# A change to a kernel

A Trainium2 kernel in raw Bass. Each change is traced through the code before it is run; then its result is given, and at the end why.

## The inputs

From the reference program:

~~~python
kernel_name = 'mk_sandwich_d4_jaxref_r8_53e42c'
~~~

The reference program's inputs, by name, type and shape:

~~~text
L0_attn_x: float32 [2, 1024, 512]
L0_attn_Wq: float32 [512, 16, 32]
L0_attn_bq: float32 [16, 32]
L0_attn_Wk: float32 [512, 16, 1]
L0_attn_bk: float32 [16, 1]
L0_attn_Wv: float32 [512, 16, 1]
L0_attn_bv: float32 [16, 1]
L0_ffn_gate_w: float32 [1792, 512]
L0_ffn_gate_su: float32 [1792, 4]
L0_ffn_gate_sv: float32 [4, 512]
L0_ffn_up_w: float32 [1792, 512]
L0_ffn_up_su: float32 [1792, 4]
L0_ffn_up_sv: float32 [4, 512]
L0_ffn_down_w: float32 [512, 1792]
L0_ffn_down_su: float32 [512, 4]
L0_ffn_down_sv: float32 [4, 1792]
L1_attn_Wqkv: float32 [512, 544]
L1_attn_Wo: float32 [512, 512]
L1_ffn_sign: float32 [512, 512]
L1_ffn_scale: float32 []
L2_attn_in_proj_w: float32 [10304, 512]
L2_attn_conv_weight: float32 [6144, 4]
L2_attn_conv_bias: float32 [6144]
L2_attn_dt_bias: float32 [64]
L2_attn_A_log: float32 [64]
L2_attn_D: float32 [64]
L2_attn_norm_weight: float32 [4096]
L2_attn_out_proj_w: float32 [512, 4096]
L2_ffn_scaling0: float32 [512]
L2_ffn_scaling2: float32 [512]
L2_ffn_scaling4: float32 [512]
L2_ffn_bias: float32 [512]
L2_ffn_w1_bits: int32 [512, 512]
L2_ffn_w3_bits: int32 [512, 512]
L3_attn_Wqkv: float32 [512, 384]
L3_attn_bqkv: float32 [384]
L3_attn_Wo: float32 [128, 512]
L3_attn_bo: float32 [512]
L3_ffn_gate_qweight: int32 [64, 1376]
L3_ffn_gate_scales: float16 [4, 1376]
L3_ffn_gate_zeros: int32 [4, 172]
L3_ffn_up_qweight: int32 [64, 1376]
L3_ffn_up_scales: float16 [4, 1376]
L3_ffn_up_zeros: int32 [4, 172]
L3_ffn_down_qweight: int32 [172, 512]
L3_ffn_down_scales: float16 [11, 512]
L3_ffn_down_zeros: int32 [11, 64]
~~~

## The kernel

This version passes the check below. Parts that the changes do not touch are left out, as marked.

~~~python
from contextlib import ExitStack, contextmanager
import numpy as np
import concourse.bass as bass
from concourse import mybir
F32 = mybir.dt.float32
F16 = mybir.dt.float16
I32 = mybir.dt.int32
ALU = mybir.AluOpType
ACT = mybir.ActivationFunctionType
AXX = mybir.AxisListType.X
ds = bass.ds
P = 128
# ... lines 13 to 15 left out
TPB = NT // NB
NG = 4
GT = NT // NG
GW = GT * P
C = 512
KT = C // P
EPS = 1e-5
WS = 64.0
ACTS = 64.0
H0, D0 = 32, 16
F0 = 1792 // P
RANK = 4
# ... lines 28 to 30 left out
    def add(self, n=1):
        self.off += n
# ... lines 33 to 37 left out
        self.eng, self.sem = eng, sem
# ... lines 39 to 59 left out
def build(nc, A, start=0, stop=8):
    yb = 1 if start == 0 else 0
    ctx = ExitStack()
    with ctx:
        def sb(name, shape, dt):
            return ctx.enter_context(nc.sbuf_tensor(name, shape, dt))
        def sem(name):
            return ctx.enter_context(nc.semaphore(name))
# ... lines 68 to 77 left out
        epsc = sb("epsc", [P, 8], F32)
# ... lines 79 to 103 left out
        x_sd = sem("x_sd")
# ... lines 105 to 108 left out
        xt_ok = sem("xt_ok")
        x_in = [sem(f"x_in{q}") for q in range(4)]
        x_out = sem("x_out")
        consts_ok = sem("consts_ok")
# ... lines 113 to 115 left out
        class Tail:
# ... lines 117 to 134 left out
            def act_y_norm(act, r, j, y):
                q = j % 2
                act.wait_ge(y_rs, r + 1)
                nc.scalar.activation(tmp[:, q, :], y, ACT.Identity, bias=rs[:, 0, q, 1:2],
                                     scale=rs[:, 0, q, 0:1]).then_inc(y_norm, 1)
# ... lines 140 to 163 left out
            def act_x_norm(act, n, t, j):
                q = j % 2
                act.wait_ge(x_rs, n + 1)
                nc.scalar.activation(xn[:, q, :], x[:, t, :], ACT.Identity, bias=rs[:, 1, q, 1:2],
                                     scale=rs[:, 1, q, 0:1]).then_inc(x_norm, 1)
# ... lines 169 to 177 left out
            def pe_x(pe, n, j, first=False):
                pe.wait_ge(x_norm, n + 1)
                if not first:
                    pe.wait_ge(xt_ok, n)
# ... lines 182 to 185 left out
            def act_hi(act, n, t):
                act.wait_ge(x_tr, n + 1)
                nc.scalar.activation(xt_hi[:, :, ds(t * P, P)], ps_t[:, :, :], ACT.Copy).then_inc(xt_h, 1)
            @staticmethod
            def dve_lo(dve, n, t):
                dve.wait_ge(xt_h, n + 1)
                nc.vector.tensor_tensor(xt_lo[:, :, ds(t * P, P)], ps_t[:, :, :], xt_hi[:, :, ds(t * P, P)],
                                        ALU.subtract).then_inc(xt_ok, 1)
# ... lines 194 to 264 left out
        FRONT = 136896
        w0q = carve(57344, [KT, D0, H0], F32)
        b0q = carve(65536, [D0, H0], F32)
        w0 = carve(FRONT, [KT, QKV0], F32)
        b0 = carve(FRONT + 768, [QKV0], F32)
        qkv0 = carve(FRONT + 960, [GT, QKV0], F32)
        lg0 = carve(FRONT + 1728, [GT, D0, D0], F32)
        pv0 = carve(FRONT + 5824, [GT, D0, D0], F32)
        mx0 = carve(FRONT + 9920, [GT, D0], F32)
        sm0 = carve(FRONT + 10176, [GT, D0], F32)
        o0 = carve(FRONT + 10432, [GT, D0], F32)
        sq0 = carve(FRONT + 10688, [GT, D0], F32)
        sc0 = carve(FRONT + 10944, [4, GT], F32)
# ... lines 278 to 281 left out
        rs0 = carve(FRONT + 15104, [2, 2, GT], F32)
        sd0 = carve(FRONT + 15168, [2, GT], F32)
        a0_in = sem("a0_in")
# ... lines 285 to 291 stand in the diff
        gh = carve(0, [KT, FW], F16)
        gl = carve(14336, [KT, FW], F16)
        uh = carve(2 * 14336, [KT, FW], F16)
        ul = carve(3 * 14336, [KT, FW], F16)
        dh = carve(4 * 14336, [F0, C], F16)
        dl = carve(5 * 14336, [F0, C], F16)
        hid_h = carve(86016, [F0, GW], F16)
        hid_l = carve(86016 + 14336, [F0, GW], F16)
# ... lines 300 to 306 stand in the diff
        fac_w = carve(86016, [FW], F32)
        fac_n = carve(93184, [3, C], F32)
        fac_wh = carve(133120, [FW], F16)
        fac_nh = carve(FRONT + 11776, [3, C], F16)
        QW = FW // 4
        chunks = []
        for c in range(4):
            for k in range(KT):
                for m, (h_, l_) in enumerate(((gh, gl), (uh, ul))):
                    chunks.append((m, k, slice(c * QW, (c + 1) * QW), h_[:, k, c * QW:(c + 1) * QW],
                                   l_[:, k, c * QW:(c + 1) * QW]))
        for f in range(F0):
            chunks.append((2, f, slice(0, C), dh[:, f, :], dl[:, f, :]))
        GATED1 = len(chunks) - F0
# ... lines 321 to 323 left out
        for kind, g in (("x0", 0), ("x0", 1), ("ln", 0), ("x0", 2), ("ln", 1), ("tail", 0), ("x0", 3), ("ln", 2), ("tail", 1),
                        ("ln", 3), ("tail", 2), ("tail", 3)):
            SEQ0 += [(kind, g * GT + j) for j in range(GT)]
        BATCH0 = [n for n in range(0, len(SEQ0), GT) if SEQ0[n][0] != "tail"]
        ATTN0 = ("qkv", "logits", "maxima", "weights", "means", "add")
# ... lines 329 to 369 stand in the diff
                    steps.append(("norm", n + j + 2))
# ... lines 371 to 398 stand in the diff
                steps.append(("hidden", g))
                chunk(len(chunks))
                steps += [("tile", g, j) for j in range(GT)]
# ... lines 402 to 404 left out
        w1_raw = [sem(f"w1_raw{q}") for q in range(RAW1)]
        w1_fac = sem("w1_fac")
        w1_made = sem("w1_made")
        w1_ps = sem("w1_ps")
        w1_eff = sem("w1_eff")
        w1_hi = sem("w1_hi")
        w1_lo = sem("w1_lo")
# ... lines 412 to 417 left out
        def pe_ffn(pe, s, F, gh, gl, uh, ul, dh, dl, hh, hl, w_ok, n_w, base, done=None, last_layer=False, n_down=None,
                   n_block=None):
            pe.wait_ge(w_ok, n_w)
            def group(g, carry=False):
                pe.wait_ge(xt_ok, g * GT + (NT * s + GT))
                cols = ds(g * GW, GW)
# ... lines 424 to 458 left out
        def act_ffn(act, s, F, hh, base, eps, sg, hd, y=y_psum, last_layer=False, before=None, beside=None):
            def group(g, carry=False):
                for f in range(F):
# ... lines 462 to 466 left out
                    nc.scalar.activation(sg[:, f % 2, :], ps_g[:, b, :], ACT.Silu, scale=1.0 / WS).then_inc(silu_ok, 1)
                    if f:
                        act.wait_ge(hid_ok, i)
                        nc.scalar.activation(hh[:, f - 1, :], hd[:, (f - 1) % 2, :], ACT.Copy).then_inc(hid_hi, 1)
# ... lines 471 to 475 left out
                nc.scalar.activation(hh[:, F - 1, :], hd[:, (F - 1) % 2, :], ACT.Copy).then_inc(hid_hi, 1)
# ... lines 477 to 483 left out
        def dve_ffn(dve, ch, s, F, hh, hl, base, sg, hd, y=y_psum, last_layer=False, beside=None):
            def group(g, carry=False):
                for f in range(F):
# ... lines 487 to 494 left out
                    if f:
                        dve.wait_ge(hid_hi, i)
                        nc.vector.tensor_tensor(hl[:, f - 1, :], hd[:, (f - 1) % 2, :], hh[:, f - 1, :],
                                                ALU.subtract).then_inc(hid_lo, 1)
# ... lines 499 to 503 left out
                nc.vector.tensor_tensor(hl[:, F - 1, :], hd[:, (F - 1) % 2, :], hh[:, F - 1, :],
                                        ALU.subtract).then_inc(hid_lo, 1)
# ... lines 506 to 514 left out
        QR = 3 * D2
# ... lines 516 to 626 left out
        def steps2():
            steps, r, rows, slot3 = [], 0, 0, -1
# ... lines 629 to 929 left out
        def arena_free(eng, layer):
            if layer > start:
                if layer == 1:
                    eng.wait_ge(xt_ok, 2 * NT)
# ... lines 934 to 937 left out
        def load_x(sp, q):
            xin = A["L0_attn_x"].rearrange("b (t p) c -> p (b t) c", p=P)
            sp.dma_start(x[:, q * 4:(q + 1) * 4, :], xin[:, q * 4:(q + 1) * 4, :]).then_inc(x_in[q], 16)
        def sp_l0_attn(sp):
            sp.dma_start(w0q, A["L0_attn_Wq"].rearrange("(k p) d h -> p k d h", p=P)).then_inc(a0_in, 16)
            sp.dma_start(w0[:, :, D0:2 * D0], A["L0_attn_Wk"].rearrange("(k p) d h -> p k (d h)", p=P)).then_inc(a0_in, 16)
            sp.dma_start(w0[:, :, 2 * D0:], A["L0_attn_Wv"].rearrange("(k p) d h -> p k (d h)", p=P)).then_inc(a0_in, 16)
            row = lambda n, w: A[n].rearrange("a b -> (a b)").rearrange("(o n) -> o n", o=1).broadcast_to([P, w])
            sp.dma_start(b0q.rearrange("p d h -> p (d h)"), row("L0_attn_bq", C)).then_inc(a0_in, 16)
            sp.dma_start(b0[:, D0:2 * D0], row("L0_attn_bk", D0)).then_inc(a0_in, 16)
# ... lines 948 to 964 stand in the diff
                name = ("gate_wT", "up_wT", "down_wT")[m]
                sp.dma_start(raw1[:, i % RAW1, 0:w], A[name][k * P:(k + 1) * P, cols]).then_inc(w1_raw[i % RAW1], 16)
        def sp_out(sp):
            xout = A["out"].rearrange("b (t p) c -> p (b t) c", p=P)
            for q in range(4):
                if stop > 1:
                    sp.wait_ge(x_new, (stop - start - yb - 1) * NT + (q + 1) * 4)
                else:
                    sp.wait_ge(xt_ok, 2 * NT)
# ... lines 974 to 985 stand in the diff
                    if b >= 2:
                        pool.wait_ge(x_norm, BATCH0[b - 2] + GT)
                    pool.wait_ge(x_mv, n + GT)
                    nc.gpsimd.tensor_tensor(rs0[:, b % 2, 0, :], sd0[:, b % 2, :], epsc[:, 4:5].broadcast_to([P, GT]),
                                            ALU.pow).then_inc(x_sd, GT)
                elif what == "means":
                    pool.wait_ge(a0_var, 2 * n + 1)
                    nc.gpsimd.tensor_tensor(sc0[:, 2, :], sc0[:, 1, :], epsc[:, 4:5].broadcast_to([P, GT]),
                                            ALU.pow).then_inc(a0_var, 1)
                elif what == "chunk":
                    if n < len(chunks):
                        w = chunks[n][2].stop - chunks[n][2].start
                        raw = raw1[:, n % RAW1, 0:w]
# ... lines 999 to 1016 stand in the diff
                    last.then_inc(x_tr, 1)
                elif what == "qkv":
# ... lines 1019 to 1025 stand in the diff
                            last = three(pe, psum[:, 7 if n else 2, j * QKV0:(j + 1) * QKV0], xt_hi[:, k, cols],
                                         xt_lo[:, k, cols], w0h[:, k, :], w0l[:, k, :], k == 0, k == KT - 1)
                    last.then_inc(a0_qkv, 1)
                elif what == "chunk":
                    for i in ((0, 1) if n == 0 else (n + 1,)):
                        if i < len(chunks):
# ... lines 1032 to 1034 left out
                elif what == "carry":
                    Tail.pe_x(pe, entry0("tail", n * GT + GT - 1), GT - 1)
                elif what == "tile":
# ... lines 1038 to 1042 left out
                    for f in range(F0):
                        if j == 0:
                            pe.wait_ge(hid_lo, g * F0 + f + 1)
                            if g == 0:
                                if f == 0:
                                    pe.wait_ge(w1_rk, len(chunks))
                                pe.wait_ge(w1_lo, GATED1 + f + 1)
# ... lines 1050 to 1054 left out
        def pe_l0_block(pe, what, g, f):
            i, cols, fc = g * F0 + f, slice(g * GW, (g + 1) * GW), slice(f * P, (f + 1) * P)
            bank = 2 * (f % 2) + (what == "up")
            high, low = (gh, gl) if what == "gate" else (uh, ul)
            if what == "gate":
                if f == 0:
                    pe.wait_ge(xt_ok, entry0("ln", g * GT) + GT)
                if f >= 2:
                    pe.wait_ge(hid_ok, i - 1)
                if g == 0:
                    pe.wait_ge(w1_lo, block1(f))
            for k in range(KT):
                last = three(pe, ps_g[:, bank, :], high[:, k, fc], low[:, k, fc], xt_hi[:, k, cols], xt_lo[:, k, cols],
                             k == 0, k == KT - 1)
            last.then_inc(gate_ready if what == "gate" else up_ready, 1)
        def rank(pe, i):
# ... lines 1071 to 1077 stand in the diff
                nc.tensor.matmul(ps_y[:, i % 2, 0:w], fac_nh[0:FR, m, k * P:(k + 1) * P], fac_wh[0:FR, cols],
                                 start=True, stop=True).then_inc(w1_ps, 1)
            else:
# ... lines 1081 to 1093 stand in the diff
                        act.wait_ge(x_tr, n - 1)
                    nc.scalar.activation(xn[:, n % 2, :], x[:, SEQ0[n][1], :], ACT.Identity, bias=rs0[:, b, 1, j:j + 1],
                                         scale=rs0[:, b, 0, j:j + 1]).then_inc(x_norm, 1)
                elif what == "hi":
                    i = SEQ0[n][1]
                    act.wait_ge(x_tr, n + 1)
                    nc.scalar.activation(xt_hi[:, :, ds(i * P, P)], psum[:, bank0(n), :].rearrange("p (k c) -> p k c", k=KT),
                                         ACT.Copy).then_inc(xt_h, 1)
                elif what == "qkv" and n == 0:
# ... lines 1103 to 1110 stand in the diff
                        act.wait_ge(w1_ps, n + 1)
                        if n >= 2:
# ... lines 1113 to 1123 stand in the diff
                    act.wait_ge(gate_ready, i + 1)
                    if f >= 2:
                        act.wait_ge(hid_ok, i - 1)
                    nc.scalar.activation(sg1[:, f % 2, :], ps_g[:, 2 * (f % 2), :], ACT.Silu, scale=1.0 / WS).then_inc(silu_ok, 1)
                elif what == "up":
                    if f[0]:
                        act_l0_high(act, n, f[0] - 1)
                    if n == 1 and f[0] in WITHIN2:
                        k = WITHIN2.index(f[0])
                        act.wait_ge(a2_in, 32 * (k // 2 + 1))
                        nc.scalar.activation(a2_wh[:, k, :], a2_raw[:, k % 2, :], ACT.Copy, scale=WS).then_inc(a2_whi, 1)
                elif what == "hidden":
                    act_l0_high(act, n, F0 - 1)
                elif what == "carry":
                    Tail.act_hi(act, entry0("tail", n * GT + GT - 1), n * GT + GT - 1)
                elif what == "tile":
                    j = f[0]
                    i = n * GT + j
                    e = entry0("tail", i)
# ... lines 1143 to 1145 left out
                    if j:
                        Tail.act_hi(act, e - 1, i - 1)
        def act_l0_high(act, g, f):
            act.wait_ge(hid_ok, g * F0 + f + 1)
# ... lines 1150 to 1159 stand in the diff
                                                   op0=ALU.mult, op1=ALU.subtract).then_inc(w1_made, 1)
                elif what == "stat":
                    kind, i = SEQ0[n]
                    b, j = BATCH0.index(n // GT * GT) % 2, n % GT
                    if j == 0:
                        if kind == "x0":
# ... lines 1166 to 1171 left out
                elif what == "var":
                    b = BATCH0.index(n) % 2
                    ch.wait(ch())
                    nc.vector.tensor_scalar(sd0[:, b, :], mv0[:, b, :, 1], 1.0, float(EPS), ALU.mult, ALU.add).then_inc(x_mv, GT)
                elif what == "scale":
# ... lines 1177 to 1179 left out
                                                   op0=ALU.mult, op1=ALU.mult).then_inc(x_rs, GT)
                elif what == "lo":
                    kind, i = SEQ0[n]
# ... lines 1183 to 1193 stand in the diff
                        nc.vector.scalar_tensor_tensor(out=w0l, in0=w0, scalar=WS, in1=w0h, op0=ALU.mult,
                                                       op1=ALU.subtract).then_inc(a0_w, 1)
                    dve.wait_ge(a0_qkv, n + 1)
                    psq = psum[:, 7 if n else 2, 0:GT * QKV0].rearrange("p (j w) -> p j w", j=GT)
                    ch.link(nc.vector.scalar_tensor_tensor(out=qkv0, in0=psq, scalar=1.0 / WS,
                                                           in1=b0.unsqueeze(1).broadcast_to([P, GT, QKV0]),
                                                           op0=ALU.mult, op1=ALU.add))
                    ch.mark(nc.vector.tensor_tensor(lg0, qkv0[:, :, 0:D0].unsqueeze(3).broadcast_to([P, GT, D0, D0]),
                                                    qkv0[:, :, D0:2 * D0].unsqueeze(2).broadcast_to([P, GT, D0, D0]),
                                                    ALU.mult))
                elif what == "logits":
                    ch.wait(ch())
                    ch.link(nc.vector.tensor_reduce(mx0, lg0, AXX, ALU.max))
# ... lines 1207 to 1213 stand in the diff
                elif what == "weights":
                    ch.wait(ch())
                    nc.vector.reciprocal(sm0, sm0)
                    ch.link(nc.vector.tensor_reduce(o0, pv0, AXX, ALU.add))
                    ch.link(nc.vector.tensor_tensor(o0, o0, sm0, ALU.mult))
                    ch.link(nc.vector.tensor_reduce(sc0[:, 0, :], o0, AXX, ALU.add))
                    ch.mark(nc.vector.tensor_scalar(sc0[:, 0, :], sc0[:, 0, :], 1.0 / D0, None, ALU.mult))
                elif what == "means":
                    ch.wait(ch())
                    ch.link(nc.vector.tensor_tensor(o0, o0, sc0[:, 0, :].unsqueeze(2).broadcast_to([P, GT, D0]),
                                                    ALU.subtract))
                    ch.link(nc.vector.tensor_tensor(sq0, o0, o0, ALU.mult))
                    ch.link(nc.vector.tensor_reduce(sc0[:, 3, :], sq0, AXX, ALU.add))
                    nc.vector.tensor_scalar(sc0[:, 1, :], sc0[:, 3, :], 1.0 / D0, float(EPS), ALU.mult,
# ... lines 1228 to 1235 left out
                elif what == "up":
# ... lines 1237 to 1246 left out
                    if g == 1 and f in WITHIN2:
                        k = WITHIN2.index(f)
                        dve.wait_ge(a2_whi, k + 1)
                        nc.vector.scalar_tensor_tensor(out=a2_wl[:, k, :], in0=a2_raw[:, k % 2, :], scalar=WS,
                                                       in1=a2_wh[:, k, :], op0=ALU.mult, op1=ALU.subtract).then_inc(a2_wlo, 1)
# ... lines 1252 to 1265 left out
        def dve_l0_low(dve, g, f):
            dve.wait_ge(hid_hi, g * F0 + f + 1)
            nc.vector.tensor_tensor(hid_l[:, f, :], hd1[:, f % 2, :], hid_h[:, f, :], ALU.subtract).then_inc(hid_lo, 1)
        def sp_l1_attn(sp):
            sp.wait_ge(w1_lo, len(chunks))
# ... lines 1271 to 1306 left out
        def k_rows(eng, r, b):
            eng.wait_ge(a2_md, r + 3)
            for rep, src in enumerate((a2_kh, a2_kl, a2_kh)):
                for half in range(2):
                    eng.dma_start(a2_ks[b][row_group(half, rep * D2, D2)], src[0:D2]).then_inc(a2_dma, 16)
        def q_rows(eng, r, gg, heads=range(8)):
            eng.wait_ge(a2_md, r + 3)
            for h in heads:
                for rep, src in enumerate((a2_qh, a2_qh, a2_ql)):
                    eng.dma_start(a2_qs[row_group(h // 4, rep * D2, D2), h % 4:H2 // 2:4, gg * GW:(gg + 1) * GW],
# ... lines 1317 to 1323 stand in the diff
                    pool.wait_ge(y_mv, p + (NT * (s - yb) + 1))
                    nc.gpsimd.tensor_tensor(rs[:, 0, q, 0:1], sd[:, 0, q:q + 1], epsc[:, 4:5], ALU.pow).then_inc(y_sd, 1)
                elif what == "x_sd":
# ... lines 1327 to 1331 left out
        def pe_l1_attn(pe):
            s = 2 - start
            pe.wait_ge(a2_wlo, KT)
            pe.wait_ge(xt_ok, NT * s + TPB)
            def key_unit(out, b, gg):
                cols = slice(b * (TPB * P) + gg * GW, b * (TPB * P) + (gg + 1) * GW)
# ... lines 1338 to 1348 left out
            def query_unit(out, b, gg, f):
                cols = slice(b * (TPB * P) + gg * GW, b * (TPB * P) + (gg + 1) * GW)
# ... lines 1351 to 1355 left out
            def max_unit(out, p, u):
# ... lines 1357 to 1363 left out
                rows = row_group(half, 0, QR + 2)
# ... lines 1365 to 1377 left out
            def score_unit(p, i):
# ... lines 1379 to 1383 left out
                rows = row_group(h4 % 2, 0, QR + 3)
# ... lines 1385 to 1403 left out
            for what, p, *u in STEPS2:
                if what == "ring":
# ... lines 1406 to 1410 left out
                    if RING2[p] == ("kp", 1, 0):
                        pe.wait_ge(xt_ok, NT * (s + 1))
# ... lines 1413 to 1436 left out
                elif what in ("heads0", "heads1"):
# ... lines 1438 to 1441 left out
                    else:
                        pe.wait_ge(xt_ok, NT * (s + 1) + p)
# ... lines 1444 to 1469 left out
        def act_l1_attn(act):
            s = 2 - start
            act.sem_inc(a2_e, 2)
            for what, p, *u in STEPS2:
                if what == "ring" and p == LAST1:
                    Tail.act_hi(act, NT * (s + 1) - 1, NT - 1)
                if what == "ring" and RING2[p] == ("vp", 0):
# ... lines 1477 to 1479 left out
                    nc.scalar.activation(a2_oh, a2_rwo, ACT.Copy, scale=WS).then_inc(a2_whi, 1)
                if what == "ring":
                    kind, *piece = RING2[p]
                    bank = psum[:, p % 3, :]
                    if kind == "kp":
# ... lines 1485 to 1488 left out
                        nc.scalar.activation(a2_kh[0:D2, gg * GW:(gg + 1) * GW], bank[0:D2, :], ACT.Copy,
                                             scale=1.0 / WS).then_inc(a2_khi, 1)
                    elif kind == "qp":
# ... lines 1492 to 1495 left out
                        nc.scalar.activation(a2_qh[:, f, :], bank, ACT.Copy, scale=0.25 / WS).then_inc(a2_qhi, 1)
                elif what == "row":
# ... lines 1498 to 1501 left out
                    nc.scalar.activation(a2_mt[0:H2], psum[0:H2, 3 + e % 3, 0:P], ACT.Copy, scale=-1.0).then_inc(a2_e, 1)
                elif what == "score":
# ... lines 1504 to 1510 left out
                    nc.scalar.activation(a2_ps[group % 3][:, u[0] % 4, :], psum[:, 3 + e % 3, :], ACT.Exp).then_inc(a2_e, 1)
                elif what == "evacuate":
# ... lines 1513 to 1516 left out
                    nc.scalar.activation(a2_ac[half], psum[:, 6, :], ACT.Copy).then_inc(a2_ev, 1)
                elif what == "turn_hi":
                    act.wait_ge(a2_tr, p + 1)
                    nc.scalar.activation(a2_ah.rearrange("p k c -> p (k c)"), ps_m, ACT.Copy,
                                         scale=ACTS).then_inc(a2_thi, 1)
# ... lines 1522 to 1526 left out
                elif what == "hi":
                    b, t = SEQ2[p]
                    act.wait_ge(x_tr, p + (NT * (s + 1) + 1))
                    nc.scalar.activation(xt_hi[:, :, ds((b * TPB + t) * P, P)], ps_m.rearrange("p (k c) -> p k c", k=KT),
                                         ACT.Copy).then_inc(xt_h, 1)
# ... lines 1532 to 1539 left out
        def dve_l1_attn(dve, ch):
# ... lines 1541 to 1548 left out
            for what, p, *u in STEPS2:
                if what == "ring" and p == LAST1:
                    Tail.dve_lo(dve, NT * (s + 1) - 1, NT - 1)
                if what == "ring":
# ... lines 1553 to 1561 left out
                    elif kind == "vp":
# ... lines 1563 to 1566 left out
                        if piece[0] == 0:
                            dve.wait_ge(a2_whi, KT + 1)
                            nc.vector.scalar_tensor_tensor(out=a2_ol, in0=a2_rwo, scalar=WS, in1=a2_oh, op0=ALU.mult,
                                                           op1=ALU.subtract).then_inc(a2_wlo, 1)
                    elif kind == "kp":
# ... lines 1572 to 1574 left out
                        nc.vector.scalar_tensor_tensor(out=a2_kl[0:D2, w], in0=bank[0:D2, :], scalar=1.0 / WS,
                                                       in1=a2_kh[0:D2, w], op0=ALU.mult,
                                                       op1=ALU.subtract).then_inc(a2_md, 1)
                    else:
# ... lines 1579 to 1581 left out
                        nc.vector.scalar_tensor_tensor(out=a2_ql[:, f, :], in0=bank, scalar=0.25 / WS, in1=a2_qh[:, f, :],
                                                       op0=ALU.mult, op1=ALU.subtract).then_inc(a2_md, 1)
# ... lines 1584 to 1596 left out
                elif what == "turn_lo":
                    dve.wait_ge(a2_thi, p + 1)
                    nc.vector.scalar_tensor_tensor(out=a2_al.rearrange("p k c -> p (k c)"), in0=ps_m, scalar=ACTS,
                                                   in1=a2_ah.rearrange("p k c -> p (k c)"), op0=ALU.mult,
                                                   op1=ALU.subtract).then_inc(a2_tlo, 1)
# ... lines 1602 to 1627 left out
                elif what == "lo":
                    i = SEQ2[p][0] * TPB + SEQ2[p][1]
                    dve.wait_ge(xt_h, p + (NT * (s + 1) + 1))
                    nc.vector.tensor_tensor(xt_lo[:, :, ds(i * P, P)], ps_m.rearrange("p (k c) -> p k c", k=KT),
                                            xt_hi[:, :, ds(i * P, P)], ALU.subtract).then_inc(xt_ok, 1)
# ... lines 1633 to 1640 left out
        def act_l1_weights(act):
            act.wait_ge(s3_in, 16)
            nc.scalar.activation(s3_h, s3_raw, ACT.Copy, scale=WS).then_inc(s3_w, 1)
# ... lines 1644 to 1646 left out
            nc.scalar.activation(s3_s[:, 2:3], s3_s[:, 1:2], ACT.Exp, scale=-1.0).then_inc(s3_sp, 1)
            act.wait_ge(s3_sp, 2)
            nc.scalar.activation(s3_s[:, 3:4], s3_s[:, 2:3], ACT.Ln, bias=1.0).then_inc(s3_sp, 1)
        def dve_l1_weights(dve):
            dve.wait_ge(s3_w, 1)
            nc.vector.scalar_tensor_tensor(out=s3_l, in0=s3_raw, scalar=WS, in1=s3_h, op0=ALU.mult,
                                           op1=ALU.subtract).then_inc(s3_w, 1)
# ... lines 1654 to 1681 left out
        def act_l1_ffn(act, t):
            for what, e in steps3(t):
# ... lines 1684 to 1690 left out
                elif what == "hi":
                    i = tile3(e)
                    act.wait_ge(x_tr, n + 1)
                    nc.scalar.activation(xt_hi[:, :, i * P:(i + 1) * P], psum[:, 2, :].rearrange("p (k c) -> p k c", k=KT),
                                         ACT.Copy).then_inc(xt_h, 1)
# ... lines 1696 to 1761 left out
        QI, QS = 2 * KT, 3 * KT
# ... lines 1763 to 1829 left out
        def act_piece(act, gi, j):
            act.wait_ge(m4_ri[j % 2], (gi * (QS // 2) + (j // 2 + (1 - 3 if j % 2 else 1 + 3))) * 16)
            q = j % QS
            if q < QI:
                v = nc.scalar.activation(m4_wh[:, q % KT, q // KT * SW:(q // KT + 1) * SW], m4_raw[:, j % 2, :], ACT.Copy,
                                         scale=WS)
            else:
                v = nc.scalar.activation(m4_wh[:, q - QI, IW:], m4_raw[:, j % 2, 0:C], ACT.Copy,
                                         scale=m4_nw[:, q - QI:q - QI + 1])
# ... lines 1839 to 1848 left out
        def act_first_piece(act, i):
            q = FIRST4[i]
            act.wait_ge(m4_ri[i // 7], 16 if i == 7 else 16 * (i + 1))
            nc.scalar.activation(m4_wh[:, q % KT, q // KT * SW:(q // KT + 1) * SW], m4_raw[:, i // 7, :], ACT.Copy,
                                 scale=WS).then_inc(m4_whi, 1)
# ... lines 1854 to 1959 left out
        def before(act, gi, x, q):
# ... lines 1961 to 2392 left out
        def chunk(pe, gi, j):
            n, tok = gi * CG + j, slice(j % 4 * P, (j % 4 + 1) * P)
            pe.wait_ge(m4_sk, n + 1)
            pe.wait_ge(m4_bk, n + 2)
            for i in range(4):
                last = nc.tensor.matmul(psum[:, 3, i * P:(i + 1) * P], m4_st[:, i * P:(i + 1) * P],
                                        m4_xc[j // 4 % 2][:, 1, tok], start=True, stop=True)
            last.then_inc(m4_ii, 1)
            pe.wait_ge(m4_mk, n + 2)
            pe.wait_ge(m4_x2, n * 2 + 1)
            pe.wait_ge(m4_yk, n + 1)
            for i in range(HG):
                e = i % 2
                last = nc.tensor.matmul(psum[e * PS:(e + 1) * PS, 2, (i // 2) * P:(i // 2 + 1) * P],
                                        m4_x12[:, i * PS:(i + 1) * PS], m4_e[j % 2][:, i, :], start=True, stop=True)
            last.then_inc(m4_ia, 1)
            pe.wait_ge(m4_x2, n * 2 + 2)
            nc.tensor.matmul(psum[:, 6, :], m4_bt, m4_x12[:, GF:], start=True, stop=True).then_inc(m4_sn, 1)
        def out_proj(pe, gi, j, after=None):
# ... lines 2412 to 2427 left out
        def late_steps():
# ... lines 2429 to 2433 left out
            planes = {u + 3: u for u in range(first)}
# ... lines 2435 to 2440 left out
            def weights(n):
# ... lines 2442 to 2560 left out
        def pool_late(pool, ch):
            less = {}
            pool.wait_ge(x_back, 32)
            for what, u, *f in STEPS5:
# ... lines 2565 to 2577 left out
                elif what == "w_part":
                    n = f[0]
                    cols, high, low = early7(u, n)
# ... lines 2581 to 2607 left out
        def act_late(act):
            for what, u, *f in STEPS5:
# ... lines 2610 to 2626 left out
                elif what == "h_hi":
# ... lines 2628 to 2631 left out
                    nc.scalar.activation(s5_hh[g % 2][:, f, :], psum[:, f % 2, :], ACT.Copy,
                                         scale=s5_s2[:, f:f + 1]).then_inc(s5_hhi, 1)
                elif what == "plain":
# ... lines 2635 to 2641 left out
                    nc.scalar.activation(a6_qk[:, f, :], psum[:, k_bank(g, f), :], ACT.Identity, bias=a6_b[:, f:f + 1],
                                         scale=1.0 / WS).then_inc(a6_pf, 1)
# ... lines 2644 to 2939 left out
        def part7(i):
            m, c, rows = pieces7[i]
            _, h_, l_, _ = mats7[m]
            n = rows * 8
            if m < 2:
                at, w = blocks7[c]
                wide = lambda t: t[:, 0:KT * w].rearrange("p (k n) -> p k n", k=KT)
# ... lines 2947 to 3014 left out
        def act_l3_ffn(act):
# ... lines 3016 to 3018 left out
            def to_f16(g):
                def go(j):
# ... lines 3021 to 3023 left out
                    nc.scalar.activation(y7[:, j % 2, :], ps_y[:, j % 2, :], ACT.Copy,
                                         scale=1.0 / (WS * ACTS)).then_inc(y_ready, 1)
# ... lines 3026 to 3093 left out
def constants():
# ... lines 3095 to 3097 left out
    hi = slope.astype(np.float16)
    lo = (slope - hi.astype(np.float32)).astype(np.float16)
# ... lines 3100 to 3138 left out
def lay_out(i):
    t = lambda a: np.ascontiguousarray(np.asarray(a).T)
    cols = lambda a: np.ascontiguousarray(np.asarray(a).reshape(-1, P).T)
# ... lines 3142 to 3164 left out
    A = {k: nc.dram_tensor(k, a.shape, mybir.dt.from_np(a.dtype), kind="ExternalInput").ap()
         for k, a in arrays.items()}
# ... lines 3167 to 3169 left out
~~~

## The check

Each version is built for the chip and then run in the instruction-level simulator with its race detector on. The run must end, and the outputs must be finite and agree with the reference within bounds. A version can fail by a data race, a semaphore race, a deadlock, NaN or inf, wrong values, a read of memory that it has not written, or a refusal by the build. The simulator fills memory that was never written with NaN and refuses most reads of bytes that still belong to an earlier tile.

## Change 1, to the kernel above

~~~diff
--- before.py
+++ after.py
@@ -285,7 +285,6 @@
         a0_w = sem("a0_w")
         a0_qkv = sem("a0_qkv")
         a0_lg = sem("a0_lg")
-        a0_ex = sem("a0_ex")
         a0_var = sem("a0_var")
         x_sd0 = sem("a0_x")
         FW = F0 * P
@@ -300,7 +299,7 @@
         SCR = 114688
         sg1 = carve(SCR, [2, GW], F32)
         hd1 = carve(SCR + 4096, [2, GW], F32)
-        RAW1 = 3
+        RAW1 = 4
         raw1 = carve(SCR + 8192, [RAW1, C], F32)
         rank1 = tmp
         FR = 76
@@ -329,41 +328,43 @@
         def entry0(kind, i):
             return SEQ0.index((kind, i))
         def bank0(n):
-            return 6 + n % 2 if n < 2 * GT else 6
+            return 6 + n % 2 if n < 3 * GT else 6
         def steps0():
             steps, made = [], 0
             def chunk(n=1):
                 nonlocal made
                 for _ in range(n):
-                    if made <= len(chunks):
+                    if made < len(chunks) + 2:
                         steps.append(("chunk", made))
                         made += 1
             def planes(n):
                 return [("tr", n), ("hi", n), ("lo", n)]
-            n = entry0("x0", 0)
-            steps.append(("factors", 0))
-            steps += [("stat", n + j) for j in range(GT)] + [("var", n)]
-            chunk(2)
-            steps += [("scale", n), ("norm", n), ("norm", n + 1)]
+            n, m = entry0("x0", 0), entry0("x0", GT)
+            steps += [("stat", n + j) for j in range(GT)] + [("var", n), ("scale", n), ("norm", n), ("norm", n + 1), ("factors", 0)]
             for j in range(GT):
                 steps += planes(n + j)
                 if j + 2 < GT:
                     steps.append(("norm", n + j + 2))
+                if j == 0:
+                    steps.append(("w0", 0))
+                elif j < 3:
+                    steps.append(("stat", m + j - 1))
                 chunk()
-            m = entry0("x0", GT)
             steps.append(("qkv", 0))
-            steps += [("stat", m), ("stat", m + 1)]
+            chunk()
+            steps += [("logits", 0), ("stat", m + 2), ("stat", m + 3), ("var", m)]
+            chunk()
+            steps += [("maxima", 0), ("scale", m), ("norm", m), ("norm", m + 1)]
+            chunk()
+            steps += [("weights", 0), *planes(m), ("norm", m + 2)]
+            chunk()
+            steps += [("means", 0), *planes(m + 1), ("norm", m + 3), ("add", 0)]
             chunk(2)
-            steps += [("logits", 0), ("stat", m + 2), ("stat", m + 3), ("var", m), ("maxima", 0), ("scale", m), ("weights", 0)]
-            chunk(2)
-            steps += [("norm", m), ("norm", m + 1), *planes(m), ("means", 0)]
-            chunk(2)
-            steps += [("norm", m + 2), *planes(m + 1), ("add", 0)]
-            chunk()
             n = entry0("ln", 0)
             steps += [("stat", n + j) for j in range(GT)] + [("var", n)]
             chunk()
-            steps += [("norm", m + 3), *planes(m + 2), *planes(m + 3), ("scale", n), ("norm", n), ("norm", n + 1)]
+            steps += [*planes(m + 2), *planes(m + 3), ("scale", n), ("norm", n), ("norm", n + 1)]
+            chunk()
             for j in range(GT):
                 steps += planes(n + j)
                 if j + 2 < GT:
@@ -371,28 +372,26 @@
                 if j % 2:
                     chunk()
             for g in range(NG):
-                before, after = {}, {}
-                add = lambda where, f, *what: where.setdefault(f, []).extend(what)
+                after = {}
+                add = lambda f, *what: after.setdefault(f, []).extend(what)
                 def batch(n, f):
-                    add(after, f, *[("stat", n + j) for j in range(GT)], ("var", n))
-                    add(after, f + 1, ("scale", n), ("norm", n), ("norm", n + 1))
+                    add(f, *[("stat", n + j) for j in range(GT)], ("var", n))
+                    add(f + 1, ("scale", n), ("norm", n), ("norm", n + 1))
                     for j in range(GT):
-                        add(before, f + 2 + j, ("tr", n + j))
-                        add(after, f + 2 + j, ("hi", n + j), ("lo", n + j))
+                        add(f + 2 + j, ("tr", n + j))
+                        add(f + 3 + j, ("hi", n + j), ("lo", n + j))
                         if j + 2 < GT:
-                            add(after, f + 2 + j, ("norm", n + j + 2))
+                            add(f + 3 + j, ("norm", n + j + 2))
+                if g + 2 < NG:
+                    batch(entry0("x0", (g + 2) * GT), 0)
                 if g + 1 < NG:
-                    add(after, 1, ("qkv", g + 1))
-                    for q, part in enumerate(ATTN0[1:]):
-                        add(after, 2 + q, (part, g + 1))
-                    batch(entry0("ln", (g + 1) * GT), 8)
-                if g + 2 < NG:
-                    batch(entry0("x0", (g + 2) * GT), 2)
+                    for q, part in enumerate(ATTN0):
+                        add(1 + q, (part, g + 1))
+                    batch(entry0("ln", (g + 1) * GT), 7)
                 for f in range(F0):
                     steps.append(("gate", g, f))
                     if g and f == 1:
                         steps.append(("carry", g - 1))
-                    steps.extend(before.get(f, []))
                     steps.append(("up", g, f))
                     chunk(2)
                     steps.extend(after.get(f, []))
@@ -948,17 +947,11 @@
             sp.dma_start(b0[:, 2 * D0:], row("L0_attn_bv", D0)).then_inc(a0_in, 16)
         def sp_l0(sp):
             load_x(sp, 0)
-            sp.wait_ge(w1_made, 2)
-            for m, (wide, narrow) in enumerate((("gate_suT", "gate_sv"), ("up_suT", "up_sv"), ("down_sv", "down_suT"))):
-                for part in range(3):
-                    rows = slice(32 * part + RANK * m, 32 * part + RANK * (m + 1))
-                    sp.dma_start(fac_w[rows, :], A[wide]).then_inc(w1_fac, 16)
-                    sp.dma_start(fac_n[rows, m, :], A[narrow]).then_inc(w1_fac, 16)
+            sp_l0_attn(sp)
+            load_x(sp, 1)
             for i, (m, k, cols, _, _) in enumerate(chunks):
-                if i == 2:
-                    sp_l0_attn(sp)
-                if i in (4, 10, 16):
-                    load_x(sp, 1 + (i - 4) // 6)
+                if i in (12, 20):
+                    load_x(sp, 2 + (i - 12) // 8)
                 if i >= RAW1:
                     sp.wait_ge(w1_lo, i - RAW1 + 1)
                 w = cols.stop - cols.start
@@ -974,12 +967,14 @@
                 sp.dma_start(xout[:, q * 4:(q + 1) * 4, :], x[:, q * 4:(q + 1) * 4, :]).then_inc(x_out, 16)
             sp.wait_ge(x_out, 64)
         def pool_consts(pool, ch):
+            nc.gpsimd.memset(fac_n[0:FR], 0.0).then_inc(consts_ok, 1)
             ch.link(nc.gpsimd.memset(ident[:, :], 0.0))
             nc.gpsimd.affine_select(out=ident[:, :], in_=ident[:, :], compare_op=ALU.not_equal, fill=1.0, base=0,
                                     pattern=[[-1, P]], channel_multiplier=1).then_inc(consts_ok, 1)
             for i, e in ((0, EPS), (1, EPS * (WS * ACTS) ** 2), (2, EPS * WS ** 2), (4, -0.5)):
                 nc.gpsimd.memset(epsc[:, i:i + 1], float(e)).then_inc(consts_ok, 1)
         def pool_l0(pool):
+            pool.wait_ge(consts_ok, 6)
             for what, n, *f in STEPS0:
                 if what == "var":
                     b = BATCH0.index(n)
@@ -999,18 +994,18 @@
                         pool.wait_ge(w1_rk, n + 1)
                         pool.wait_ge(w1_raw[n % RAW1], 16 * (n // RAW1 + 1))
                         nc.gpsimd.tensor_tensor(raw, rank1[:, n % 2, 0:w], raw, ALU.mult).then_inc(w1_eff, 1)
-                    if n:
-                        m, k, cols, h_, l_ = chunks[n - 1]
+                    if n >= 2:
+                        m, k, cols, h_, l_ = chunks[n - 2]
                         w = cols.stop - cols.start
-                        pool.wait_ge(w1_hi, n)
-                        nc.gpsimd.tensor_tensor(l_, raw1[:, (n - 1) % RAW1, 0:w], h_, ALU.subtract).then_inc(w1_lo, 1)
+                        pool.wait_ge(w1_hi, n - 1)
+                        nc.gpsimd.tensor_tensor(l_, raw1[:, (n - 2) % RAW1, 0:w], h_, ALU.subtract).then_inc(w1_lo, 1)
         def pe_l0(pe):
-            pe.wait_ge(consts_ok, 5)
+            pe.wait_ge(consts_ok, 6)
             for what, n, *f in STEPS0:
                 if what == "tr":
                     pe.wait_ge(x_norm, n + 1)
                     if n >= 2:
-                        pe.wait_ge(xt_ok, n - 1 if n < 2 * GT else n)
+                        pe.wait_ge(xt_ok, n - 1 if n < 3 * GT else n)
                     for k in range(KT):
                         last = nc.tensor.transpose(psum[:, bank0(n), k * P:(k + 1) * P], xn[:, n % 2, k * P:(k + 1) * P],
                                                    ident[:, :])
@@ -1019,7 +1014,7 @@
                     if n == 0:
                         pe.wait_ge(a0_w, 4)
                     pe.wait_ge(xt_ok, entry0("x0", n * GT) + GT)
-                    pe.wait_ge(a0_lg, n + 1)
+                    pe.wait_ge(a0_lg, 2 * n + 1)
                     for j in range(GT):
                         for k in range(KT):
                             cols = slice(n * GW + j * P, n * GW + (j + 1) * P)
@@ -1071,7 +1066,7 @@
             m, k, cols, _, _ = chunks[i]
             w = cols.stop - cols.start
             if i == 0:
-                pe.wait_ge(w1_made, 6)
+                pe.wait_ge(w1_made, 5)
             if i >= 2:
                 pe.wait_ge(w1_rk, i - 1)
             if m < 2:
@@ -1081,13 +1076,18 @@
                 nc.tensor.matmul(ps_y[:, i % 2, 0:w], fac_wh[0:FR, k * P:(k + 1) * P], fac_nh[0:FR, 2, :],
                                  start=True, stop=True).then_inc(w1_ps, 1)
         def act_l0(act):
-            act.wait_ge(consts_ok, 5)
+            act.wait_ge(w1_made, 1)
+            act.wait_ge(consts_ok, 6)
+            for m, (wide, narrow) in enumerate((("gate_suT", "gate_sv"), ("up_suT", "up_sv"), ("down_sv", "down_suT"))):
+                for part in range(3):
+                    rows = slice(32 * part + RANK * m, 32 * part + RANK * (m + 1))
+                    act.dma_start(fac_w[rows, :], A[wide]).then_inc(w1_fac, 16)
+                    act.dma_start(fac_n[rows, m, :], A[narrow]).then_inc(w1_fac, 16)
+            act.wait_ge(w1_fac, 18 * 16)
+            nc.scalar.activation(fac_wh[0:FR, :], fac_w[0:FR, :], ACT.Copy, scale=WS).then_inc(w1_made, 1)
+            nc.scalar.activation(fac_nh[0:FR], fac_n[0:FR], ACT.Copy, scale=WS).then_inc(w1_made, 1)
             for what, n, *f in STEPS0:
-                if what == "factors":
-                    act.wait_ge(w1_fac, 18 * 16)
-                    nc.scalar.activation(fac_wh[0:FR, :], fac_w[0:FR, :], ACT.Copy, scale=WS).then_inc(w1_made, 1)
-                    nc.scalar.activation(fac_nh[0:FR], fac_n[0:FR], ACT.Copy, scale=WS).then_inc(w1_made, 1)
-                elif what == "norm":
+                if what == "norm":
                     b, j = BATCH0.index(n // GT * GT) % 2, n % GT
                     act.wait_ge(x_rs, n // GT * GT + GT)
                     if n >= 2:
@@ -1103,8 +1103,8 @@
                     act.wait_ge(a0_w, 2)
                     nc.scalar.activation(w0h, w0, ACT.Copy, scale=WS).then_inc(a0_w, 1)
                 elif what == "logits":
-                    act.wait_ge(a0_lg, n + 2)
-                    nc.scalar.activation(lg0, lg0, ACT.Exp, scale=float(D0) ** -0.5).then_inc(a0_ex, 1)
+                    act.wait_ge(a0_lg, 2 * n + 2)
+                    nc.scalar.activation(lg0, lg0, ACT.Exp, scale=float(D0) ** -0.5).then_inc(a0_lg, 1)
                 elif what == "chunk":
                     if n < len(chunks):
                         w = chunks[n][2].stop - chunks[n][2].start
@@ -1113,11 +1113,11 @@
                             act.wait_ge(w1_eff, n - 1)
                         nc.scalar.activation(rank1[:, n % 2, 0:w], ps_y[:, n % 2, 0:w], ACT.Copy,
                                              scale=1.0 / WS).then_inc(w1_rk, 1)
-                    if n:
-                        m, k, cols, h_, l_ = chunks[n - 1]
+                    if n >= 2:
+                        m, k, cols, h_, l_ = chunks[n - 2]
                         w = cols.stop - cols.start
-                        act.wait_ge(w1_eff, n)
-                        nc.scalar.activation(h_, raw1[:, (n - 1) % RAW1, 0:w], ACT.Copy).then_inc(w1_hi, 1)
+                        act.wait_ge(w1_eff, n - 1)
+                        nc.scalar.activation(h_, raw1[:, (n - 2) % RAW1, 0:w], ACT.Copy).then_inc(w1_hi, 1)
                 elif what == "gate":
                     g, f = n, f[0]
                     i = g * F0 + f
@@ -1150,10 +1150,9 @@
             nc.scalar.activation(hid_h[:, f, :], hd1[:, f % 2, :], ACT.Copy).then_inc(hid_hi, 1)
         def dve_l0(dve, ch):
             nc.vector.memset(fac_w[0:FR, :], 0.0).then_inc(w1_made, 1)
-            nc.vector.memset(fac_n[0:FR], 0.0).then_inc(w1_made, 1)
             for what, n, *f in STEPS0:
                 if what == "factors":
-                    dve.wait_ge(w1_made, 4)
+                    dve.wait_ge(w1_made, 3)
                     nc.vector.scalar_tensor_tensor(out=fac_wh[64:FR, :], in0=fac_w[64:FR, :], scalar=WS, in1=fac_wh[64:FR, :],
                                                    op0=ALU.mult, op1=ALU.subtract).then_inc(w1_made, 1)
                     nc.vector.scalar_tensor_tensor(out=fac_nh[32:44], in0=fac_n[32:44], scalar=WS, in1=fac_nh[32:44],
@@ -1183,11 +1182,11 @@
                     dve.wait_ge(xt_h, n + 1)
                     nc.vector.tensor_tensor(xt_lo[:, :, ds(i * P, P)], psum[:, bank0(n), :].rearrange("p (k c) -> p k c", k=KT),
                                             xt_hi[:, :, ds(i * P, P)], ALU.subtract).then_inc(xt_ok, 1)
-                    if n == 0:
-                        dve.wait_ge(a0_in, 96)
-                        nc.vector.tensor_reduce(w0[:, :, 0:D0], w0q, AXX, ALU.add).then_inc(a0_w, 1)
-                        nc.vector.tensor_reduce(b0[:, 0:D0], b0q, AXX, ALU.add).then_inc(a0_w, 1)
-                        nc.vector.memset(sc0, 0.0).then_inc(a0_lg, 1)
+                elif what == "w0":
+                    dve.wait_ge(a0_in, 96)
+                    nc.vector.tensor_reduce(w0[:, :, 0:D0], w0q, AXX, ALU.add).then_inc(a0_w, 1)
+                    nc.vector.tensor_reduce(b0[:, 0:D0], b0q, AXX, ALU.add).then_inc(a0_w, 1)
+                    nc.vector.memset(sc0, 0.0).then_inc(a0_lg, 1)
                 elif what == "qkv":
                     if n == 0:
                         dve.wait_ge(a0_w, 3)
@@ -1207,7 +1206,7 @@
                     nc.vector.tensor_tensor(lg0, lg0, mx0.unsqueeze(3).broadcast_to([P, GT, D0, D0]),
                                             ALU.subtract).then_inc(a0_lg, 1)
                 elif what == "maxima":
-                    dve.wait_ge(a0_ex, n + 1)
+                    dve.wait_ge(a0_lg, 2 * n + 3)
                     nc.vector.tensor_tensor(pv0, lg0, qkv0[:, :, 2 * D0:].unsqueeze(2).broadcast_to([P, GT, D0, D0]),
                                             ALU.mult)
                     ch.mark(nc.vector.tensor_reduce(sm0, lg0, AXX, ALU.add))
@@ -1317,7 +1316,7 @@
                                  src[h * D2:(h + 1) * D2]).then_inc(a2_dma, 16)
         def pool_l1_attn(pool):
             s = 2 - start
-            pool.wait_ge(consts_ok, 5)
+            pool.wait_ge(consts_ok, 6)
             for what, p, *u in STEPS2:
                 if what == "y_sd":
                     q = p % 2
~~~

### Trace

1. The diff in order.
 - `a0_ex` is removed.
 - `RAW1` goes 3 to 4, which grows `raw1` and `w1_raw`.
 - `bank0` alternates banks 6 and 7 up to n<12.
 - `steps0` gets a new prologue, a `w0` step, chunk steps 0..47, one `after` table, and `tr` split from `hi`/`lo`.
 - SP loads attention weights first, then x quarters at i=12 and 20. The factor DMAs move to ACT.
 - The `fac_n` memset moves to Pool, so `consts_ok` totals 6.
 - The subtract pass lags by two chunks.
 - The PE `tr` wait follows 3*GT. `a0_lg` is shared by DVE and ACT. `w1_made` thresholds drop by one.

2. Space. `raw1` starts at 114688+8192=122880. At 4*512*4=8192 bytes it ends at 131072. `fac_wh` starts at 133120, and its 3584 bytes end at 136704, below FRONT 136896. No printed carve occupies 129024..131072 in layer 0. Later-layer carves are left out, but `sp_l1_attn` starts with `wait_ge(w1_lo, len(chunks))`, after the last use of `raw1`.

3. Factors. Can a DMA land before its memset? DVE's `fac_w` memset gives `w1_made`=1. Pool gives `consts_ok` one for `fac_n`, one for `ident` and four for `epsc`, six in all. ACT waits for 1 and 6, then issues 18 DMAs to distinct rows and waits 288 on `w1_fac`. Its two copies raise `w1_made` to 3, DVE's `wait_ge(w1_made, 3)` passes, and two subtractions give 5, which `rank(0)` awaits. Only DVE can supply the first increment, since ACT's follow its own wait. Rows reach 64+12=76=FR, all zeroed first. A waiter on `consts_ok` 5 in unprinted code cannot be judged.

4. Does the earlier factor work block the start? DVE reaches `factors` after `scale`, which needs only Pool's `x_sd`. Pool waits its own six constants. ACT waits DMAs and a memset. No cycle.

5. Attention weights. `sp_l0_attn` makes six DMAs, 96. The `w0` step waits 96, raises `a0_w` to 2 and `a0_lg` to 1. ACT `qkv` n=0 waits 2 and gives 3, DVE gives 4, PE waits 4. `w0q` (57344..65536) lies under `dh`. ACT first writes `dh` for chunk 32, long after its own wait for the reductions. `b0q` is covered by the same wait.

6. `a0_lg` values: the sc0 memset gives 1. Logits 0 gives 2 (DVE), ACT waits 2n+2=2 and exp gives 3, DVE `maxima` waits 3. For n=1 the values are 4, 5, 5; for n=3 they are 8, 9, 9. Can a wait be met by the wrong engine? After logits 0, DVE's next increment follows its wait for ACT's last, and ACT's follows a wait for DVE's, so from 2 on the values alternate strictly. PE waits 2n+1: for n=2 that is 5, after exp 1, which follows DVE's read of bank 7 in `qkv` 1. For n=1 it waits 3, produced in the prologue. This closes both the race and the deadlock question.

7. Bank 7. Transposes n=5,7,9,11 use it, and `qkv` 1 also writes it. PE gate(0,0) waits `xt_ok` 12, so ACT and DVE are finished with n=11 before `qkv` 1 at f=1. For n<12, `tr` n waits n-1, meaning tile n-2 in the same bank was read. `tr` 12 waits 12, and later ones use bank 6 with all prior tiles read. `qkv` 0 uses bank 2, next written by gate(0,1), also behind `xt_ok` 12, which DVE raises after its `qkv` 0 read. The Trainium skill's PSUM page puts the hazard at bank × quadrant, and these waits meet that.

8. Prologue `norm`. norm 4 waits `x_tr` 3, norm 6 waits 5 (`tr` 4 earlier), norm 7 waits 6 (`tr` 5 in `planes(m+1)`, before it). norm 8 waits 7 and norm 9 waits 8, after `planes(m+2)` and `planes(m+3)`. `rs0[0]` for ln 0 is rewritten by Pool only after `x_norm` 4, and `mv0[0]` is reused after scale 0. Stats of x0 1 cover m, m+1 (j=1,2) and m+2, m+3 after logits. ln 0 stats come after `add` 0.

9. Loop batches. x0: stat f=0, scale 1, `tr` 2..5, hi/lo 3..6, norms 3,4. In f=3 the list is hi0, lo0, norm2, tr1, and `tr` 1 waits lo0, already listed. ln: stat 7, after `add` at 6; hi/lo reach f=13, the last f of F0=14, so none is dropped. norm n+2 at f+3 needs `tr` n from f+2. norm for x0 3 at f=1 needs the carry transpose, listed at gate f=1.

10. Chunk pipeline. len(chunks)=32+14=46, steps 0..47. At step n ACT writes h of n-2 after `w1_eff` n-1, Pool writes l of n-2 after `w1_hi` n-1. Step 0: rank and product only. Step 2: `w1_eff` 1, `w1_hi` 1, `w1_lo` 1. Step 47: all reach 46. SP load i waits `w1_lo` i-3. For i=4 that is 1, from step 2, while Pool needs raw 4 at step 4. Slot i%4 is then free, and each slot semaphore has one DMA in flight.

11. Do gates starve under the extra lag? The prologue has 4+1+1+1+1+2+1+1+2=14 steps, so `w1_lo`=12. By column coverage (`block1` itself is left out) f=0 needs 8. f=3 needs 16 and has 20 steps, 18. f=7 needs 24 and has 28 steps, 26. f=10 needs 32 and has 34 steps, exactly 32. Down chunks finish by `chunk(len(chunks))` before `tile`. The tightest case closes exactly.

12. x loads: quarter 2 is behind `w1_lo` 8, met in the prologue, and used at g=0 f=0. Quarter 3 is behind 16 and first used in g=1. Quarter 1 goes before all chunks. No cycle.

13. DVE chain: `maxima` marks and `weights` waits the latest mark; only `scale` lies between. `means` follows the mark of `weights`; `lo` between them touches none of its buffers.

14. No fault stands. The riskiest new access is PE's bank 7 write by `qkv` 1 after transposes there, closed by `pe.wait_ge(xt_ok, entry0("ln", g * GT) + GT)`. The exact margin at f=10 comes next. The forecast is a pass, with residual doubt on unprinted `consts_ok` waits and carves.

Verdict before the run: it passes the check (chance of passing: 83 in 100).

### Result

The version passed the check. It also gave the right result on a Trainium2 chip.

## Why change 1 passed

A near version failed with a data race:

~~~text
RaceCondition: Single-core race (core 0)
READ(epsc) without proper synchronization with prior op WRITE(epsc) which is Pool instruction #12, but this READ is only synchronized with Pool instructions through #6.
Prior Instruction I-666 :  PL Memset out=[dt.float32@epsc_set+4:[[8, 128], [1, 1]]] mode=Const constant=3204448256  update:S[consts_ok]++1
Current Instruction I-668 :  PL TensorTensor out=[dt.float32@arena_set+38000:[[38100, 128], [1, 4]]] in=[dt.float32@arena_set+38016:[[38100, 128], [1, 4]], dt.float32@epsc_set+4:[[8, 128], [0, 4]]] op=AluOpType.pow  update:S[x_sd]+=4
~~~

From that version to this one:

~~~diff
--- before.py
+++ after.py
@@ -975,4 +975,5 @@
                 nc.gpsimd.memset(epsc[:, i:i + 1], float(e)).then_inc(consts_ok, 1)
         def pool_l0(pool):
+            pool.wait_ge(consts_ok, 6)
             for what, n, *f in STEPS0:
                 if what == "var":
~~~

The tightest place is Pool's first `pow`, which reads `epsc[:, 4:5]` shortly after Pool's own memset of it. `pool_consts` now makes six `consts_ok` increments: `fac_n`, `ident` and four `epsc` columns. `pool.wait_ge(consts_ok, 6)` therefore proves that every one has completed.

The near version differs only by that line. Its message names I-666, the -0.5 memset at `epsc_set+4`, and I-668, the `pow` with `S[x_sd]+=4`, synchronized only through Pool #6 while the write is #12.

In the earlier kernel the order came indirectly. `("factors", 0)` came first, so DVE waited `w1_made` 4. That needed ACT's two copies, which came after ACT's `wait_ge(consts_ok, 5)`. Only then could DVE raise `x_mv`, on which Pool waits. The change puts `stat` and `var` before `factors`, and that chain is gone.

The rule, from the message, is that Pool's program order alone does not order this read after the write. The Trainium skill's GPSIMD page likewise says consecutive Pool instructions are no barrier between Q7 cores. Its measured case is a different core's partitions, whereas both operands here appear to start at partition 0. The near version on a chip: not run.

The trace in hindsight. The forecast was right. Steps 3 and 6 to 11 closed most real risks. Step 4 mentioned that "Pool waits its own six constants" but only to exclude a cycle; the removed `factors` ordering and the `epsc` read were never traced, and step 14 ranked bank 7 as riskiest.

Step 1, "SP loads attention weights first": `load_x(sp, 0)` comes before `sp_l0_attn(sp)`, and `load_x(sp, 1)` directly after it.

Step 7, "Transposes n=5,7,9,11 use it": every odd n below 12 does, so also 1 and 3.

Step 13, "only `scale` lies between": true of the prologue alone. In the g loop, `maxima` is at f=3 and `weights` at f=4, with an `up` between, and a `lo` when g is 0 or 1.

Steps 2, 3, 11 and 13 leaned on left-out carves, `consts_ok` waiters, `block1` and the chain class. The pass settles these for this version.

To carry over. When steps are reordered or a wait moves, check which same-engine Pool write-then-read pairs were ordered only through another engine's chain, and find the wait that now covers the last write, here the `epsc` memset before `pow`.
